# Transformer forward: grouped-query attention, routed expert feed-forward, gated attention unit

A Trainium2 kernel in raw Bass, and a series of changes to it. Each change is traced through the code, then its result is given.

The printed part of the first layer normalises x, projects it to queries, keys and values, and runs grouped-query attention over 32 query blocks per batch with eight key tiles each. Each engine has its own instruction stream, and counting semaphores are the only order between streams; most waits grow with the batch index b. PE transposes and multiplies into psum, ACT copies out of psum and takes exponentials, the vector engine handles statistics, maxima, the low part of the queries and residual adds, and Pool splits keys into high and low parts, makes the high part of the queries and accumulates exponentials. SP moves per-block operands with DMAs that wait on the counts of the engines that make or release them. Before the batch loop, PE also transposes 16 weight tiles into psum columns 2048 to 4095, and ACT copies them into wt for the later layers.

## The inputs

The reference program's inputs, by name, type and shape:

~~~text
L0_attn_x: float32 [2, 1024, 128]
L0_attn_ln_scale: float32 [128]
L0_attn_ln_bias: float32 [128]
L0_attn_Wq: float32 [128, 1024]
L0_attn_Wkv: float32 [128, 512]
L0_attn_qn_scale: float32 [64]
L0_attn_qn_bias: float32 [64]
L0_attn_kn_scale: float32 [64]
L0_attn_kn_bias: float32 [64]
L0_attn_Wout: float32 [1024, 128]
L0_ffn_W1: float32 [8, 128, 512]
L0_ffn_b1: float32 [8, 512]
L0_ffn_W2: float32 [8, 512, 128]
L0_ffn_b2: float32 [8, 128]
L0_ffn_Wr: float32 [128, 8]
L0_ffn_br: float32 [8]
L0_ffn_gamma: float32 [128]
L0_ffn_beta: float32 [128]
L1_attn_key_in: float32 [256, 4, 128]
L1_attn_value_in: float32 [256, 4, 128]
L1_attn_ln_g: float32 [128]
L1_attn_ln_b: float32 [128]
L1_attn_Wu: float32 [256, 128]
L1_attn_bu: float32 [256]
L1_attn_Wv: float32 [256, 128]
L1_attn_bv: float32 [256]
L1_attn_Wb: float32 [128, 128]
L1_attn_bb: float32 [128]
L1_attn_qqw: float32 [128]
L1_attn_qqb: float32 [128]
L1_attn_qkw: float32 [128]
L1_attn_qkb: float32 [128]
L1_attn_lqw: float32 [128]
L1_attn_lqb: float32 [128]
L1_attn_lkw: float32 [128]
L1_attn_lkb: float32 [128]
L1_attn_Wo: float32 [128, 256]
L1_attn_bo: float32 [128]
L1_attn_w_rel: float32 [127]
L1_ffn_w_gate: int32 [384, 128]
L1_ffn_w_up: int32 [384, 128]
L1_ffn_w_down: int32 [128, 384]
~~~

## The kernel

This version passes the check below. Parts that the changes do not touch are left out, as marked.

~~~python
from contextlib import ExitStack
import numpy as np
import concourse.bass as bass
from concourse import mybir
F32 = mybir.dt.float32
F32R = mybir.dt.float32r
I32 = mybir.dt.int32
U32 = mybir.dt.uint32
ALU = mybir.AluOpType
ACT = mybir.ActivationFunctionType
AX_X = mybir.AxisListType.X
P = 128
BATCH, SEQ, DIM = 2, 1024, 128
TILES = SEQ // P
HEADS, GROUPS, DH = 16, 4, 64
INNER, KV = HEADS * DH, GROUPS * DH
NORMED = HEADS + GROUPS
QKV = INNER + 2 * KV
EXPERTS, HID, TOP = 8, 512, 2
FT = HID // P
EH, S = 256, 128
UVB = 2 * EH + S
CHUNK = 64
HID1 = 384
HT = HID1 // P
SCALE1 = 1.0 / 127.0
LN_EPS, ATT_EPS = 1e-5, 1e-6
TURNED = HEADS // 2 + GROUPS
UNITS = 4
BLOCKS = HEADS // 2 * TILES // 2
BODY = 4
BODIES = BLOCKS // BODY
QB = 2 * P
KR = DH + UNITS
LATE = 4
FIRST = 1
T = 4
CW = T * P
CHUNKS = BATCH * TILES // T
PAIRED = [0, 2, 1, 3]
LNS = 4 * CHUNKS
W_UVB, W_O, W_GATE, W_UP, W_DOWN, W_TILES = 0, 5, 7, 10, 13, 16
def column(v):
    return v.rearrange("(p a) -> p a", a=1)
def row(v):
    return v.rearrange("(a n) -> a n", a=1)
def everywhere(v, parts=P):
    return v.partition_broadcast(parts)
def over_last(t, n):
    return t.unsqueeze(2).broadcast_to([t.shape[0], t.shape[1], n])
def over_mid(t, m):
    return t.unsqueeze(1).broadcast_to([t.shape[0], m, t.shape[1]])
def build(nc, a, turn, out):
    with ExitStack() as ctx:
        def sb(name, shape, dt=F32, where=ctx):
            return where.enter_context(nc.sbuf_tensor(name, shape, dt))
        def sem(name):
            return ctx.enter_context(nc.semaphore(name))
        psum = ctx.enter_context(nc.psum_tensor("psum", [P, 4096], F32))
# ... lines 60 to 78 left out
def first_layer(nc, a, xv, x, ident, wt, psum, sb, sem, c):
    with ExitStack() as own:
        def mine(name, shape, dt=F32):
            return sb(name, shape, dt, own)
        wqkv = mine("wqkv", [P, QKV])
        wmean = mine("wmean", [P, NORMED])
        wout = mine("wout", [P, HEADS // 2, DIM])
        aln_s = mine("aln_s", [P, 1])
        aln_b = mine("aln_b", [P, 1])
        qk_s = mine("qk_s", [P, 2])
        qk_o = mine("qk_o", [P, 2])
        st = mine("st", [P, BATCH, 4, TILES])
        hst = mine("hst", [P, 4, NORMED])
        qh = mine("qh", [P, HEADS // 2, SEQ], F32R)
        ql = mine("ql", [P, HEADS // 2, SEQ], F32R)
        kh = mine("kh", [P, GROUPS, SEQ], F32R)
        kl = mine("kl", [P, GROUPS, SEQ], F32R)
        vb = mine("vb", [P, GROUPS, TILES, DH])
        qs = [mine(f"qs{i}", [P, UNITS, P], F32R) for i in range(BODY)]
        qm = [mine(f"qm{i}", [P, UNITS, P], F32R) for i in range(BODY)]
        kg = mine("kg", [P, SEQ], F32R)
        kgl = mine("kgl", [P, SEQ], F32R)
        vg = mine("vg", [P, TILES, DH])
        PT = TILES * 2 * QB
        space = mine("space", [P, 12 * SEQ])
# ... lines 104 to 112 left out
        rawi = space[:, 9 * SEQ:9 * SEQ + (W_TILES - W_GATE) * P].bitcast(I32)
        at = 0
        spaces = []
        for size in (NORMED * DH, SEQ, TURNED * P, TURNED * P, TURNED * P, NORMED * DH, NORMED * DH):
            spaces.append(space[:, at:at + size])
            at += size
        hsq = spaces[0]
        xnt = spaces[1]
        qn = spaces[2][:, 0:INNER].rearrange("p (h d) -> p h d", d=DH)
        kn = spaces[2][:, INNER:].rearrange("p (g t d) -> p g t d", t=2, d=DH)
        t1 = [t.rearrange("p (h q) -> p h q", q=P) for t in spaces[3:5]]
        qk_raw = spaces[5:7]
        cen = [space[:, (3 + i) * SEQ:(4 + i) * SEQ].rearrange("p (j d) -> p j d", d=DIM) for i in range(BATCH)]
# ... lines 126 to 130 left out
        r_in = sem("r_in")
        ident_made = sem("ident_made")
        w_float = sem("w_float")
        w_turned = sem("w_turned")
        w_kept = sem("w_kept")
        dve_step = sem("dve_step")
        act_step = sem("act_step")
        pool_step = sem("pool_step")
        cen_made = sem("cen_made")
        sq_made = sem("sq_made")
        var_made = sem("var_made")
        root_made = sem("root_made")
        xn_made = sem("xn_made")
        xn_turned = sem("xn_turned")
        xnt_made = sem("xnt_made")
        w_centred = sem("w_centred")
        qkv_made = sem("qkv_made")
        hsq_made = sem("hsq_made")
        hvar_made = sem("hvar_made")
        hroot_made = sem("hroot_made")
        hsum = sem("hsum")
        raw_made = sem("raw_made")
        keep_made = sem("keep_made")
        kn_made = sem("kn_made")
        qn_made = sem("qn_made")
        v_made = sem("v_made")
        twin_made = sem("twin_made")
        qn_turned = sem("qn_turned")
        t1_keys_made = sem("t1_keys_made")
        t1_made = sem("t1_made")
        keys_high_made = sem("keys_high_made")
        high_made = sem("high_made")
        low_made = sem("low_made")
        keys_low_made = sem("keys_low_made")
        q_in = [sem(f"q_in{i}") for i in range(BODY)]
        k_in = [sem(f"k_in{i}") for i in range(4)]
        v_in = [sem(f"v_in{i}") for i in range(4)]
        scored = sem("scored")
        max_made = sem("max_made")
        max_turned = sem("max_turned")
        max_placed = sem("max_placed")
        key_scored = sem("key_scored")
        exp_made = sem("exp_made")
        pool_added = sem("pool_added")
        late_added = sem("late_added")
        pv_made = sem("pv_made")
# ... lines 177 to 193 left out
        for half in range(2):
            rows = slice(half * DH, (half + 1) * DH)
            mine_small += [(qk_s[rows, 0:1], column(a["L0_attn_qn_scale"])), (qk_s[rows, 1:2], column(a["L0_attn_kn_scale"])),
                           (qk_o[rows, 0:1], column(a["L0_attn_qn_bias"])), (qk_o[rows, 1:2], column(a["L0_attn_kn_bias"]))]
        N_RAW, N_SMALL = 7, len(mine_small)
# ... lines 199 to 203 left out
        def exists(beta, part, back):
            return {"first": beta >= back, "mid": True, "last": beta < back}[part]
        block = own.enter_context(nc.Block())
        @block.sync
        def _(sp):
            sp.dma_start(x[:, 0], xv[0]).then_inc(x_in[0], 16)
            sp.dma_start(x[:, 1], xv[1]).then_inc(x_in[1], 16)
            for dst, src in mine_small:
                sp.dma_start(dst, src).then_inc(c_in, 16)
            sp.dma_start(wqkv[:, 0:INNER], a["L0_attn_Wq"]).then_inc(w_in, 16)
            sp.dma_start(wqkv[:, INNER:QKV], a["L0_attn_Wkv"]).then_inc(w_in, 16)
            for dst, src in small:
                sp.dma_start(dst, src).then_inc(shared_in, 16)
            with sp.Fori(0, BATCH) as b:
                def load_q(i, beta, wait=True):
                    n = BODY * i + beta
                    to = beta % BODY
                    if wait:
                        sp.wait_ge(key_scored, (b * BLOCKS + n - BODY + 1) * TILES)
                    at = bass.ds(n * QB, QB)
                    for h in range(2):
                        rows, cols = slice(h * DH, (h + 1) * DH), slice(2 * h, 2 * h + 2)
                        high = qh[rows, :, :].bitcast(F32).rearrange("p h q -> p (h q)")[:, at]
                        low = ql[rows, :, :].bitcast(F32).rearrange("p h q -> p (h q)")[:, at]
                        for dst, src in ((qs[to][0:DH, cols, :], high), (qs[to][DH:P, cols, :], low), (qm[to][0:DH, cols, :], high)):
                            sp.dma_start(dst.rearrange("p u q -> p (u q)").bitcast(F32), src).then_inc(q_in[to], 16)
                def load_k(i, quarter, wait=True):
                    if wait:
                        sp.wait_ge(key_scored, (b * BLOCKS + BODY * i - 1) * TILES + 2 * quarter + 2)
                    at = slice(quarter * QB, (quarter + 1) * QB)
                    sp.dma_start(kg[:, at].bitcast(F32), kh[:, :, at].bitcast(F32)[:, bass.ds(i // 2, 1), :].rearrange("p g k -> p (g k)")).then_inc(k_in[quarter], 16)
                    sp.dma_start(kgl[0:KR, at].bitcast(F32), kl[0:KR, :, at].bitcast(F32)[:, bass.ds(i // 2, 1), :].rearrange("p g k -> p (g k)")).then_inc(k_in[quarter], 16)
                def load_v(i, quarter, wait=True):
                    if wait:
                        sp.wait_ge(pv_made, (b * BLOCKS + BODY * i - 1) * TILES + 2 * quarter + 2)
                    at = slice(2 * quarter, 2 * quarter + 2)
                    sp.dma_start(vg[:, at, :], vb[:, i // 2, at, :]).then_inc(v_in[quarter], 16)
                def body(i, last):
                    load_q(i, 2)
                    for quarter in range(4):
                        load_k(i, quarter)
                        if quarter:
                            load_v(i, quarter - 1)
                    load_q(i, 3)
                    load_v(i, 3)
                    if not last:
                        load_q(i, 4)
                        load_q(i, 5)
                for t in range(4):
                    for made in (keys_low_made, v_made):
                        sp.wait_ge(made, TILES * b + 2 * t + 2)
                    load_k(0, t, wait=False)
                    load_v(0, t, wait=False)
                    for made in (high_made, low_made):
                        sp.wait_ge(made, TILES * b + 2 * t + 2)
                    load_q(0, t, wait=False)
                load_q(0, 4)
                load_q(0, 5)
                with sp.Fori(1, BODIES - 1) as i:
                    body(i, last=False)
                body(BODIES - 1, last=True)
        @block.gpsimd
        def _(pool):
            pool.memset(ident[:, :], 0.0).then_inc(pool_step, 1)
            pool.memset(c["ones_square"][:, :], 1.0).then_inc(pool_step, 1)
            pool.wait_ge(pool_step, 1)
            pool.affine_select(out=ident[:, :], in_=ident[:, :], compare_op=ALU.not_equal, fill=1.0, base=0,
                               pattern=[[-1, P]], channel_multiplier=1).then_inc(ident_made, 1)
            with pool.Fori(0, BATCH) as b:
                def high(j):
                    at = slice(j * P, (j + 1) * P)
                    pool.wait_ge(t1_keys_made, TILES * b + j + 1)
                    pool.sem_inc(pool_step, 1)
                    pool.tensor_scalar(kh[:, :, at], t1[j % 2][:, HEADS // 2:, :], 1.0, 0.0, ALU.mult, ALU.add)\
                        .then_inc(keys_high_made, 1)
                    pool.wait_ge(keys_high_made, TILES * b + j + 1)
                    pool.tensor_tensor(kl[0:DH, :, at], t1[j % 2][0:DH, HEADS // 2:, :], kh[0:DH, :, at].bitcast(F32),
                                       ALU.subtract).then_inc(keys_low_made, 1)
                    pool.wait_ge(t1_made, TILES * b + j + 1)
                    pool.sem_inc(pool_step, 1)
                    pool.tensor_scalar(qh[:, :, at], t1[j % 2][:, 0:HEADS // 2, :], 1.0, 0.0, ALU.mult, ALU.add)\
                        .then_inc(high_made, 1)
                for j in range(TILES):
                    pool.wait_ge(kn_made, TILES * b + j + 1)
                    pool.sem_inc(pool_step, 1)
                    pool.tensor_scalar(kn[:, :, 1, :], kn[:, :, 0, :], 1.0, 0.0, ALU.mult, ALU.add).then_inc(twin_made, 1)
                    if j:
                        high(j - 1)
                high(TILES - 1)
                def slot(i, beta, part):
                    if not exists(beta, part, 1):
                        return
                    m = b * BLOCKS + BODY * i + beta - 1
                    par = (beta - 1) % 2
                    for kt in range(1, TILES if part != "last" else LATE):
                        pool.wait_ge(exp_made, m * TILES + kt + 1)
                        if kt == 1:
                            if exists(beta, part, 3):
                                pool.wait_ge(sums_made, m - 1)
                        else:
                            pool.wait_ge(pool_added, m * (TILES - 1) + kt - 1)
                        pool.tensor_tensor(acc[par], pt[par][:, 0, :] if kt == 1 else acc[par], pt[par][:, kt, :], ALU.add)\
                            .then_inc(pool_added, 1)
                for beta in range(BODY):
                    slot(0, beta, "first")
                with pool.Fori(1, BODIES) as i:
                    for beta in range(BODY):
                        slot(i, beta, "mid")
                slot(BODIES, 0, "last")
        @block.tensor
        def _(pe):
            pe.wait_ge(ident_made, 1)
            for b in range(BATCH):
                pe.wait_ge(xn_made, b + 1)
                for j in range(TILES):
                    last = pe.transpose(psum[:, b * SEQ + j * P:b * SEQ + (j + 1) * P], cen[b][:, j, :], ident[:, :])
                last.then_inc(xn_turned, 1)
            pe.wait_ge(r_in, 16 * N_RAW)
            pe.wait_ge(w_float, 1)
            for t in range(W_TILES):
                last = pe.transpose(psum[:, 2 * SEQ + t * P:2 * SEQ + (t + 1) * P], raw[:, t * P:(t + 1) * P], ident[:, :])
            last.then_inc(w_turned, 1)
            pe.wait_ge(w_kept, 1)
            pe.wait_ge(w_centred, 1)
            pe.wait_ge(keep_made, 1)
            with pe.Fori(0, BATCH) as b:
                def project(j):
                    if j:
                        pe.wait_ge(raw_made, TILES * b + j)
                        pe.wait_ge(v_made, TILES * b + j)
                    for n in range(QKV // 512):
                        last = pe.matmul(qkv[:, n * 512:(n + 1) * 512], xnt[:, j * P:(j + 1) * P],
                                         wqkv[:, n * 512:(n + 1) * 512], start=True, stop=True)
                    last.then_inc(qkv_made, 1)
                pe.wait_ge(xnt_made, b + 1)
                project(0)
                project(1)
                pe.wait_ge(x_added, FIRST + b * BLOCKS)
                for j in range(TILES):
                    if j + 2 < TILES:
                        project(j + 2)
                    pe.wait_ge(qn_made, TILES * b + j + 1)
                    if j:
                        pe.wait_ge(t1_made, TILES * b + j)
                    pe.wait_ge(twin_made, TILES * b + j + 1)
                    for h in range(TURNED):
                        last = pe.transpose(qnt[:, h * P:(h + 1) * P], spaces[2][:, h * P:(h + 1) * P], ident[:, :])
                    last.then_inc(qn_turned, 1)
                pe.wait_ge(t1_made, TILES * b + TILES)
                pe.wait_ge(keys_high_made, TILES * b + TILES)
                def unit_scores(i, beta, part, u):
# ... lines 355 to 361 left out
                    for half in range(2):
                        cols = slice(half * 512, half * 512 + 512)
                        last = pe.matmul(scores[u % 2][:, cols], qs[beta][:, u, :], kh[:, i // 2, cols], start=True, stop=True)
                    last.then_inc(scored, 1)
                def tile_scores(i, beta, part, kt):
# ... lines 367 to 371 left out
                    if not (part == "first" and beta == 1 and kt < 2):
                        pe.wait_ge(exp_made, m * TILES + kt - 1)
                    keys = slice(kt * P, (kt + 1) * P)
                    pe.matmul(key_scores[kt % 2], kg[:, keys], qs[to][:, :, :].rearrange("p u q -> p (u q)"), start=True, stop=False)
                    pe.matmul(key_scores[kt % 2], kgl[0:KR, keys], qm[to][0:KR, :, :].rearrange("p u q -> p (u q)"),
# ... lines 377 to 398 left out
                def turn_maxima(i, beta):
                    pe.wait_ge(max_made, (b * BLOCKS + BODY * i + beta + 1) * UNITS)
                    pe.matmul(scores[0][DH:KR, 0:P], nmx[:, :], ident[:, :], start=True, stop=True).then_inc(max_turned, 1)
                def project_out(i, beta):
                    m, par = b * BLOCKS + BODY * i + beta - 2, (beta - 2) % 2
# ... lines 404 to 408 left out
                def slot(i, beta, part):
                    for pair in range(TILES // 2):
                        both = (2 * pair, 2 * pair + 1)
                        if part != "last" and pair < UNITS // 2:
                            for u in both:
                                unit_scores(i, beta, part, u)
                        if exists(beta, part, 1):
                            for kt in both:
                                tile_scores(i, beta, part, kt)
                        back = 1 if pair else 2
                        if exists(beta, part, back):
                            for kt in both:
                                tile_values(i, beta, part, back, (kt - 2) % TILES)
                        if pair == 1 and exists(beta, part, 2):
                            sums(i, beta, part)
                        if pair == 2 and part != "last":
                            turn_maxima(i, beta)
                        if pair == 3 and exists(beta, part, 2):
                            project_out(i, beta)
# ... lines 428 to 435 left out
        def _(act):
# ... lines 437 to 446 left out
            for b in range(BATCH):
                act.wait_ge(var_made, b + 1)
                act.activation(st[:, b, 2, :], st[:, b, 1, :], ACT.Sqrt).then_inc(root_made, 1)
            act.wait_ge(c_in, 16 * N_SMALL)
            for b in range(BATCH):
                act.wait_ge(xn_turned, b + 1)
                act.activation((xnt, xkeep)[b], psum[:, b * SEQ:(b + 1) * SEQ], ACT.Identity, bias=aln_b[:, 0:1], scale=aln_s[:, 0:1])\
                   .then_inc((xnt_made, keep_made)[b], 1)
            act.wait_ge(w_turned, 1)
            act.activation(wt[:, 0:SEQ], psum[:, 2 * SEQ:3 * SEQ], ACT.Copy)
            act.activation(wt[:, SEQ:2 * SEQ], psum[:, 3 * SEQ:4 * SEQ], ACT.Copy).then_inc(w_kept, 1)
            with act.Fori(0, BATCH) as b:
                def scale(j):
                    act.wait_ge(qn_turned, TILES * b + j + 1)
                    if j >= 2:
                        act.wait_ge(high_made, TILES * b + j - 1)
                        act.wait_ge(low_made, TILES * b + j - 1)
                        act.wait_ge(keys_low_made, TILES * b + j - 1)
                    act.activation(t1[j % 2][:, HEADS // 2:, :].rearrange("p h q -> p (h q)"), qnt[:, HEADS // 2 * P:], ACT.Identity,
                                   bias=qk_o[:, 1:2], scale=qk_s[:, 1:2]).then_inc(t1_keys_made, 1)
                    act.activation(t1[j % 2][:, 0:HEADS // 2, :].rearrange("p h q -> p (h q)"), qnt[:, 0:HEADS // 2 * P], ACT.Identity,
                                   bias=qk_o[:, 0:1], scale=qk_s[:, 0:1]).then_inc(t1_made, 1)
                def out_of_psum(j):
                    act.wait_ge(qkv_made, TILES * b + j + 1)
                    if j >= 2:
                        act.wait_ge(qn_made, TILES * b + j - 1)
                    act.activation(qk_raw[j % 2], qkv[:, 0:NORMED * DH], ACT.Copy).then_inc(raw_made, 1)
                    act.activation(vb[:, :, j, :], qkv[:, NORMED * DH:QKV].rearrange("p (g d) -> p g d", d=DH), ACT.Copy).then_inc(v_made, 1)
                out_of_psum(0)
                for j in range(TILES):
                    act.wait_ge(raw_made, TILES * b + j + 1)
                    act.activation(hsq, qk_raw[j % 2], ACT.Square).then_inc(hsq_made, 1)
                    if j + 1 < TILES:
                        out_of_psum(j + 1)
                    act.wait_ge(hvar_made, TILES * b + j + 1)
                    act.activation(hst[:, 2, :], hst[:, 1, :], ACT.Sqrt).then_inc(hroot_made, 1)
                    if j:
                        scale(j - 1)
                scale(TILES - 1)
                def slot(i, beta, part):
                    if not exists(beta, part, 1):
                        return
                    m = b * BLOCKS + BODY * i + beta - 1
                    par = (beta - 1) % 2
                    for kt in range(TILES):
                        act.wait_ge(key_scored, m * TILES + kt + 1)
                        if exists(beta, part, 3):
                            if kt == 0:
                                act.wait_ge(pool_added, (m - 1) * (TILES - 1))
                            act.wait_ge(pv_made, (m - 2) * TILES + kt + 1)
                        act.activation(pt[par][:, kt, :], key_scores[kt % 2], ACT.Exp).then_inc(exp_made, 1)
                for beta in range(BODY):
                    slot(0, beta, "first")
                with act.Fori(1, BODIES) as i:
                    for beta in range(BODY):
                        slot(i, beta, "mid")
                slot(BODIES, 0, "last")
        @block.vector
        def _(dve):
            dve.memset(kl[DH:KR, :, :].bitcast(F32), 1.0)
            dve.sem_inc(x_added, FIRST)
            steps = 0
            for b in range(BATCH):
                xb = x[:, b, :, :]
                dve.wait_ge(x_in[b], 16)
                dve.tensor_reduce(st[:, b, 0, :], xb, AX_X, ALU.add).then_inc(dve_step, 1)
                dve.wait_ge(dve_step, steps + 1)
                dve.tensor_scalar(st[:, b, 0, :], st[:, b, 0, :], 1.0 / DIM, None, ALU.mult).then_inc(dve_step, 1)
                dve.wait_ge(dve_step, steps + 2)
                dve.tensor_tensor(cen[b], xb, over_last(st[:, b, 0, :], DIM), ALU.subtract).then_inc(cen_made, 1)
                steps += 2
            for b in range(BATCH):
# ... lines 519 to 521 left out
                dve.wait_ge(dve_step, steps)
                dve.tensor_scalar(st[:, b, 1, :], st[:, b, 1, :], (1.0 + ATT_EPS) / DIM, ATT_EPS * LN_EPS, ALU.mult, ALU.add).then_inc(var_made, 1)
            for b in range(BATCH):
                dve.wait_ge(root_made, b + 1)
                dve.reciprocal(st[:, b, 3, :], st[:, b, 2, :]).then_inc(dve_step, 1)
                steps += 1
                dve.wait_ge(dve_step, steps)
                dve.tensor_tensor(cen[b], cen[b], over_last(st[:, b, 3, :], DIM), ALU.mult).then_inc(xn_made, 1)
            dve.wait_ge(r_in, 16 * N_RAW)
            dve.tensor_scalar(raw[:, W_GATE * P:], rawi[:, :], SCALE1, None, ALU.mult).then_inc(w_float, 1)
            dve.wait_ge(w_in, 32)
            heads = wqkv[:, 0:NORMED * DH].rearrange("p (h d) -> p h d", d=DH)
            dve.tensor_reduce(wmean[:, :], heads, AX_X, ALU.add).then_inc(dve_step, 1)
            dve.wait_ge(dve_step, steps + 1)
            dve.tensor_scalar(wmean[:, :], wmean[:, :], 1.0 / DH, None, ALU.mult).then_inc(dve_step, 1)
            dve.wait_ge(dve_step, steps + 2)
            dve.tensor_tensor(heads, heads, over_last(wmean[:, :], DH), ALU.subtract).then_inc(w_centred, 1)
            dve.wait_ge(c_in, 16 * N_SMALL)
            dve.tensor_scalar(qk_s[:, 0:1], qk_s[:, 0:1], DH ** -0.5, None, ALU.mult).then_inc(dve_step, 1)
            dve.tensor_scalar(qk_o[:, 0:1], qk_o[:, 0:1], DH ** -0.5, None, ALU.mult).then_inc(dve_step, 1)
            dve.wait_ge(shared_in, 16 * len(small))
            dve.wait_ge(keep_made, 1)
            with dve.Fori(0, BATCH) as b:
                def low(j):
                    dve.wait_ge(high_made, TILES * b + j + 1)
                    dve.tensor_tensor(ql[:, :, j * P:(j + 1) * P], t1[j % 2][:, 0:HEADS // 2, :],
                                      qh[:, :, j * P:(j + 1) * P].bitcast(F32), ALU.subtract).then_inc(low_made, 1)
                for j in range(TILES):
                    n = TILES * b + j
                    dve.wait_ge(hsq_made, n + 1)
                    dve.tensor_reduce(hst[:, 0, :], hsq.rearrange("p (h d) -> p h d", d=DH), AX_X, ALU.add)\
                       .then_inc(hsum, 1)
                    dve.wait_ge(hsum, 2 * n + 1)
                    dve.tensor_scalar(hst[:, 1, :], hst[:, 0, :], 1.0 / DH, ATT_EPS, ALU.mult, ALU.add).then_inc(hvar_made, 1)
                    dve.wait_ge(hroot_made, n + 1)
                    dve.reciprocal(hst[:, 3, :], hst[:, 2, :]).then_inc(hsum, 1)
                    dve.wait_ge(hsum, 2 * n + 2)
                    if j:
                        dve.wait_ge(qn_turned, n)
                    dve.wait_ge(raw_made, n + 1)
                    heads_raw = qk_raw[j % 2].rearrange("p (h d) -> p h d", d=DH)
                    dve.tensor_tensor(kn[:, :, 0, :], heads_raw[:, HEADS:, :], over_last(hst[:, 3, HEADS:], DH), ALU.mult).then_inc(kn_made, 1)
                    dve.tensor_tensor(qn, heads_raw[:, 0:HEADS, :], over_last(hst[:, 3, 0:HEADS], DH), ALU.mult).then_inc(qn_made, 1)
                    if j >= 2:
                        low(j - 2)
                low(TILES - 2)
                def slot(i, beta, part):
                    n = b * BLOCKS + BODY * i + beta
                    def add(m, par):
                        dve.wait_ge(y_made, m + 1)
                        dve.wait_ge(x_added, FIRST + m)
                        c_at = (beta - 3) % BODY
                        at = x[:, b, 2 * c_at:2 * c_at + 2, :]
                        dve.tensor_tensor(at, at, outp[par][:, QB:2 * QB].rearrange("p (t d) -> p t d", d=DIM), ALU.add)\
                           .then_inc(x_added, 1)
                    if part != "last":
                        for u in range(UNITS):
                            dve.wait_ge(scored, n * UNITS + u + 1)
                            if u == 0 and not (part == "first" and beta == 0):
                                dve.wait_ge(max_turned, n)
                            dve.tensor_reduce(nmx[:, u:u + 1], scores[u % 2], AX_X, ALU.max, negate=True).then_inc(max_made, 1)
                            if u == 1 and exists(beta, part, 3):
                                add(n - 3, (beta - 3) % 2)
                    elif exists(beta, part, 3):
                        add(n - 3, (beta - 3) % 2)
                    if exists(beta, part, 2):
                        m, par = n - 2, (beta - 2) % 2
                        dve.wait_ge(sums_made, m + 1)
                        dve.reciprocal(rinv, outp[par][:, QB:2 * QB]).then_inc(rinv_made, 1)
                    if exists(beta, part, 2):
                        m, par = n - 2, (beta - 2) % 2
                        dve.wait_ge(rinv_made, m + 1)
                        dve.wait_ge(pv_made, (m + 1) * TILES)
                        if exists(beta, part, 4):
                            dve.wait_ge(y_made, m - 1)
                        dve.tensor_tensor(ot[par], outp[par][:, 0:QB], rinv, ALU.mult).then_inc(ot_made, 1)
                    if part != "last":
                        dve.wait_ge(max_turned, n + 1)
                        dve.tensor_tensor(qm[beta][DH:KR, :, :], over_mid(scores[0][DH:KR, 0:P], UNITS),
                                          over_last(ident[DH:KR, DH:KR], P), ALU.mult).then_inc(max_placed, 1)
                slot(0, 0, "first")
                low(TILES - 1)
# ... lines 604 to 612 left out
                for kt in range(LATE + 1, TILES):
                    dve.wait_ge(exp_made, m * TILES + kt + 1)
                    if kt > LATE + 1:
                        dve.wait_ge(late_added, b * (TILES - LATE - 2) + kt - LATE - 1)
                    if kt == TILES - 1:
                        dve.wait_ge(pool_added, m * (TILES - 1) + LATE - 1)
                    dve.tensor_tensor(late, tiles[:, LATE, :] if kt == LATE + 1 else late, tiles[:, kt, :], ALU.add)\
                       .then_inc(*((late_added, 1) if kt < TILES - 1 else (pool_added, TILES - LATE)))
                for beta in (1, 2):
                    slot(BODIES, beta, "last")
def rest(nc, a, x, ident, wt, psum, sb, sem, out, c, turn):
    gamma, beta, bo, ones, br, wr = c["gamma"], c["beta"], c["bo"], c["ones_square"], c["br"], c["wr"]
    with ExitStack() as own:
        def mine(name, shape, dt=F32):
            return sb(name, shape, dt, own)
# ... lines 628 to 701 left out
        UP = TOP * FT
        IN = UVB // P
        def batch_half(ch):
            return ch // 2, ch % 2
        def xc(ch):
            b, h = batch_half(ch)
            return x[:, b, T * h:T * (h + 1), :]
        def wide(m):
            return psum[:, (m % 4) * CW:(m % 4 + 1) * CW]
        def by_token(m):
            return psum[:, (4 + m % 2) * CW:(5 + m % 2) * CW]
        def other(m):
            return psum[:, (6 + m % 2) * CW:(7 + m % 2) * CW]
        FIRST_IN = CHUNKS * UP
        FIRST_PAIR = FIRST_IN + CHUNKS * IN
# ... lines 717 to 726 left out
        def wait_by_token(pe, m):
            if m >= 2:
                pe.wait_ge(token_out, m - 1)
        OTHER = ([("rows", n) for n in range(8)]
# ... lines 731 to 745 left out
        def _(sp):
            sp.dma_start(turn_q[:, :], turn).then_inc(turn_in, 16)
            for b in range(BATCH):
                sp.wait_ge(chosen_made, b + 1)
                es = [sp.value_load(chosen[0:1, b, k:k + 1], min_val=0, max_val=EXPERTS - 1) for k in range(TOP)]
                for k, e in enumerate(es):
                    sp.dma_start(w1s[:, b, k, :], a["L0_ffn_W1"][bass.ds(e, 1), :, :].rearrange("e d f -> d (e f)")).then_inc(up_in[b], 16)
                for k, e in enumerate(es):
                    sp.dma_start(b1s[:, b, k, :], a["L0_ffn_b1"][bass.ds(e, 1), :].rearrange("e (t f) -> f (e t)", f=P), allow_slow_non_contiguous=True).then_inc(b1_in[b], 16)
                for k, e in enumerate(es):
                    sp.dma_start(w2s[:, b, k, :, :], a["L0_ffn_W2"][bass.ds(e, 1), :, :].rearrange("e (t f) d -> f (e t) d", f=P)).then_inc(down_in[b], 16)
                    sp.dma_start(b2s[:, b, k, :], a["L0_ffn_b2"][bass.ds(e, 1), :]).then_inc(down_in[b], 16)
            for n, ch in enumerate(PAIRED):
                b, h = batch_half(ch)
                sp.wait_ge(x_final, n + 1)
                sp.dma_start(out[b].rearrange("(p j) d -> p j d", j=TILES)[:, T * h:T * (h + 1), :], xc(ch)).then_inc(stored, 16)
            sp.wait_ge(stored, 16 * CHUNKS)
        @block.gpsimd
        def _(pool):
            pool.memset(half_power[:, :], -0.5).then_inc(pool_step, 1)
            pool.wait_ge(pool_step, 1)
            roots = [0]
            def root(k, both=False):
                roots[0] += 1
                pool.wait_ge(var_made, roots[0])
                flat = inv[:, k, 0:2 if both else 1, :].rearrange("p s t -> p (s t)")
                pool.tensor_tensor(flat, flat, half_power[:, 0:2 * T if both else T], ALU.pow).then_inc(inv_made, 1)
            def shortcut(ch):
                b, h = batch_half(ch)
                k = 2 * CHUNKS + ch
                pool.wait_ge(rows_made, CHUNKS + ch + 1)
                pool.tensor_tensor(minus[:, ch, :], mv[:, k, :, 0], inv[:, k, 0, :], ALU.mult).then_inc(pool_step, 1)
                pool.tensor_tensor(xb[:, ch, :, :], xc(ch), over_mid(bo[:, :], T), ALU.add).then_inc(pool_step, 1)
                pool.wait_ge(pool_step, 1 + 4 * ch + 2)
                pool.tensor_scalar(minus[:, ch, :], minus[:, ch, :], -1.0, 0.0, ALU.mult, ALU.add).then_inc(pool_step, 1)
                pool.wait_ge(pool_step, 1 + 4 * ch + 3)
                for t in range(T):
                    last = pool.tensor_scalar(yb[:, t, :], xc(ch)[:, t, :], inv[:, k, 0, t:t + 1], minus[:, ch, t:t + 1], ALU.mult, ALU.add)
                last.then_inc(pool_step, 1)
                pool.wait_ge(pool_step, 1 + 4 * ch + 4)
                pool.tensor_tensor(xb[:, ch, :, :], xb[:, ch, :, :], yb[:, :, :], ALU.add).then_inc(short_made, 1)
            def products(h):
                pool.wait_ge(silu_made, (3 + h) * IN)
                if h:
                    pool.wait_ge(mix_made, 1)
                for n, (l, m) in ((1, (1, 0)), (2, (1, 1))):
                    last = pool.tensor_tensor(vu[:, n, :, :], uvb[:, 2 * m + h, 2:4, :], uvb[:, 2 * l + h, 0:2, :], ALU.mult)
                last.then_inc(vu_made, 1)
            for k in range(CHUNKS):
                root(k)
            for ch in range(CHUNKS):
                pool.tensor_tensor(xb[:, ch, :, :], xc(ch), over_mid(beta[:, :], T), ALU.add).then_inc(beta_added, 1)
            for ch in range(CHUNKS):
                root(CHUNKS + ch)
                root(2 * CHUNKS + ch, both=True)
                shortcut(ch)
            products(0)
            products(1)
            root(3 * CHUNKS)
            root(3 * CHUNKS + 1)
            root(3 * CHUNKS + 2)
            root(3 * CHUNKS + 3)
# ... lines 808 to 810 left out
            def next_other():
                wait_other(pe, others[0])
                others[0] += 1
                return other(others[0] - 1)
# ... lines 815 to 846 left out
            def turn_position(h):
                pe.wait_ge(heads_made, h + 1)
                pe.wait_ge(turn_in, 16)
                pe.matmul(next_other(), turn_q[:, :], heads[:, 1, 0, :], start=True, stop=True).then_inc(turned_q, 1)
            def gau_dots(h):
                for n in (0, 2, 1):
                    pe.wait_ge(prod_made, 3 * h + {0: 1, 2: 2, 1: 3}[n])
                    pe.matmul(next_other(), c["ones_square"][:, :], prod[:, n, :], start=True, stop=True).then_inc(dots_made, 1)
# ... lines 855 to 887 left out
            def spread(b):
                pe.wait_ge(wv_made, b + 1)
                pe.matmul(by_token(b)[:, P:P + TOP], ones[0:1, :], wv[:, b, 0:TOP], start=True, stop=True).then_inc(wb_spread, 1)
# ... lines 891 to 937 left out
        def _(act):
            def keep(n, ch, scale=None, bias=None, total=None):
                act.wait_ge(rows_turned, n + 1)
                at = other(OTHER.index(("rows", n)))
                if scale is None:
                    act.activation(turned[:, ch, :], at, ACT.Copy, **({} if total is None else dict(accum_out=total))).then_inc(rows_kept, 1)
                else:
                    act.activation(turned[:, ch, :], at, ACT.Identity, bias=bias, scale=scale).then_inc(rows_kept, 1)
            def gelu(ch):
                b = ch // 2
                for n in range(UP):
                    m = ch * UP + n
                    act.wait_ge(hid_made, m + 1)
                    if n == 0:
                        act.wait_ge(b1_in[b], 16 * TOP)
                        if ch >= 2:
                            act.wait_ge(ffn_made, ch - 1)
                    act.activation(hid[ch % 2][:, n, :], wide(m), ACT.Gelu, bias=b1s[:, b, n // FT, n % FT:n % FT + 1]).then_inc(gelu_made, 1)
            def silu(n, ch):
                for e in range(IN):
# ... lines 958 to 960 left out
            def relus(h):
                for i, n in enumerate((0, 2, 1)):
# ... lines 963 to 965 left out
                    act.activation(kern[:, n, :], other(OTHER.index(("dots", 4 * h + i + 1))), ACT.Relu, bias=c["rel"][:, n:n + 1],
                                   scale=1.0 / CHUNK).then_inc(relu_made, 1)
                act.wait_ge(relu_made, 3 * (h + 1))
                act.activation(kern[:, :, :], kern[:, :, :], ACT.Square).then_inc(kern_made, 1)
# ... lines 970 to 1003 left out
        def _(dve):
            steps = [0]
            def link(ins):
                steps[0] += 1
                ins.then_inc(step, 1)
                dve.wait_ge(step, steps[0])
            def moments(k, rows, eps, outer=0.0):
                for t in range(T):
                    last = dve.bn_stats(stats[:, k, t, :], rows[:, t, :])
# ... lines 1013 to 1025 left out
            def route(b):
# ... lines 1027 to 1030 left out
                link(dve.tensor_reduce(wv[:, b, 3:4], r[:, 0, :], AX_X, ALU.max))
                dve.tensor_scalar(r[:, 1, :], r[:, 0, :], wv[:, b, 3:4], None, ALU.subtract).then_inc(shifted, 1)
                dve.wait_ge(exp_made, b + 1)
                link(dve.reciprocal(wv[:, b, 2:3], wv[:, b, 2:3]))
                link(dve.tensor_scalar(r[:, 3, :], r[:, 2, :], wv[:, b, 2:3], None, ALU.mult))
                link(dve.max(r[:, 4, :], r[:, 3, :]))
                dve.max_index(chosen[:, b, :], r[:, 4, :], r[:, 3, :]).then_inc(chosen_made, 1)
                dve.tensor_tensor(r[:, 5, 0:1], r[:, 4, 1:2], r[:, 4, 0:1], ALU.subtract).then_inc(shifted, 1)
                dve.wait_ge(exp_w, b + 1)
                link(dve.tensor_scalar(r[:, 6, 1:2], r[:, 6, 0:1], 1.0, None, ALU.add))
# ... lines 1041 to 1084 left out
            def gau_same(h):
                dve.wait_ge(heads_made, h + 1)
                dve.tensor_tensor(prod[:, 0, :], heads[:, 0, 0, :], heads[:, 0, 1, :], ALU.mult).then_inc(prod_made, 1)
                dve.tensor_tensor(prod[:, 2, :], heads[:, 1, 0, :], heads[:, 1, 1, :], ALU.mult).then_inc(prod_made, 1)
            def gau_cross(h):
                dve.wait_ge(turned_q, h + 1)
                dve.tensor_tensor(prod[:, 1, :], other(OTHER.index(("turned_q", 4 * h))), heads[:, 0, 1, :], ALU.mult).then_inc(prod_made, 1)
                link(dve.tensor_tensor(vu[:, 0, :, :], uvb[:, h, 2:4, :], uvb[:, h, 0:2, :], ALU.mult))
# ... lines 1093 to 1111 left out
            def last_rows(n):
                normalise(3 * CHUNKS + n, xc(PAIRED[n]), PAIRED[n])
# ... lines 1114 to 1119 left out
            def after_gates(n):
                for k in range(HT):
                    gate_times_up(n, k)
            def final(n):
                dve.wait_ge(down_made, n + 1)
                dve.tensor_tensor(xc(PAIRED[n]), by_token(n).rearrange("p (t d) -> p t d", d=DIM), xc(PAIRED[n]), ALU.add)\
                   .then_inc(x_final, 1)
# ... lines 1127 to 1171 left out
_OUTS = [((BATCH, SEQ, DIM), "float32")]
# ... lines 1173 to 1182 left out
def kernel(**inputs):
# ... lines 1184 to 1187 left out
    for name, value in inputs.items():
        v = np.ascontiguousarray(value)
        arrays[f"in_{name}"] = v
        args[name] = nc.dram_tensor(f"in_{name}", v.shape, mybir.dt.from_np(v.dtype), kind="ExternalInput").ap()
    arrays["turn"] = turn_of_position_1()
    turn = nc.dram_tensor("turn", (S, S), F32, kind="ExternalInput").ap()
    shape, dtype = _OUTS[0]
    out = nc.dram_tensor("out_0", shape, mybir.dt.from_np(np.dtype(dtype)), kind="ExternalOutput").ap()
# ... lines 1196 to 1199 left out
~~~

## The check

Each version is built for the chip and then run in the instruction-level simulator with its race detector on. The run must end, and the outputs must be finite and agree with the reference within bounds. A version can fail by a data race (a PSUM bank conflict among them), a semaphore race, a deadlock, NaN or inf, wrong values, a read of memory that it has not written, or a refusal by the build. The simulator fills memory that was never written with NaN and refuses most reads of bytes that still belong to an earlier tile.

## Change 1, to the kernel above

This one passes the check and is taken as given; a later change starts from it.

~~~diff
--- before.py
+++ after.py
@@ -32,7 +32,7 @@
 BODIES = BLOCKS // BODY
 QB = 2 * P
 KR = DH + UNITS
-LATE = 4
+LATE = 5
 FIRST = 1
 T = 4
 CW = T * P
@@ -88,7 +88,8 @@
         qk_s = mine("qk_s", [P, 2])
         qk_o = mine("qk_o", [P, 2])
         st = mine("st", [P, BATCH, 4, TILES])
-        hst = mine("hst", [P, 4, NORMED])
+        hst = mine("hst", [P, 3, NORMED])
+        eps = mine("eps", [P, 1])
         qh = mine("qh", [P, HEADS // 2, SEQ], F32R)
         ql = mine("ql", [P, HEADS // 2, SEQ], F32R)
         kh = mine("kh", [P, GROUPS, SEQ], F32R)
@@ -146,9 +147,9 @@
         w_centred = sem("w_centred")
         qkv_made = sem("qkv_made")
         hsq_made = sem("hsq_made")
-        hvar_made = sem("hvar_made")
         hroot_made = sem("hroot_made")
         hsum = sem("hsum")
+        hinv_made = sem("hinv_made")
         raw_made = sem("raw_made")
         keep_made = sem("keep_made")
         kn_made = sem("kn_made")
@@ -269,6 +270,9 @@
             pool.wait_ge(pool_step, 1)
             pool.affine_select(out=ident[:, :], in_=ident[:, :], compare_op=ALU.not_equal, fill=1.0, base=0,
                                pattern=[[-1, P]], channel_multiplier=1).then_inc(ident_made, 1)
+            pool.wait_ge(ident_made, 1)
+            pool.memset(kl[DH:KR, :, :].bitcast(F32), 1.0).then_inc(pool_step, 1)
+            pool.wait_ge(pool_step, 3)
             with pool.Fori(0, BATCH) as b:
                 def high(j):
                     at = slice(j * P, (j + 1) * P)
@@ -323,7 +327,6 @@
             for t in range(W_TILES):
                 last = pe.transpose(psum[:, 2 * SEQ + t * P:2 * SEQ + (t + 1) * P], raw[:, t * P:(t + 1) * P], ident[:, :])
             last.then_inc(w_turned, 1)
-            pe.wait_ge(w_kept, 1)
             pe.wait_ge(w_centred, 1)
             pe.wait_ge(keep_made, 1)
             with pe.Fori(0, BATCH) as b:
@@ -478,8 +481,8 @@
                     act.activation(hsq, qk_raw[j % 2], ACT.Square).then_inc(hsq_made, 1)
                     if j + 1 < TILES:
                         out_of_psum(j + 1)
-                    act.wait_ge(hvar_made, TILES * b + j + 1)
-                    act.activation(hst[:, 2, :], hst[:, 1, :], ACT.Sqrt).then_inc(hroot_made, 1)
+                    act.wait_ge(hsum, TILES * b + j + 1)
+                    act.activation(hst[:, 1, :], hst[:, 0, :], ACT.Sqrt, bias=eps[:, 0:1], scale=1.0 / DH).then_inc(hroot_made, 1)
                     if j:
                         scale(j - 1)
                 scale(TILES - 1)
@@ -503,7 +506,7 @@
                 slot(BODIES, 0, "last")
         @block.vector
         def _(dve):
-            dve.memset(kl[DH:KR, :, :].bitcast(F32), 1.0)
+            dve.memset(eps[:, :], ATT_EPS)
             dve.sem_inc(x_added, FIRST)
             steps = 0
             for b in range(BATCH):
@@ -551,17 +554,15 @@
                     dve.wait_ge(hsq_made, n + 1)
                     dve.tensor_reduce(hst[:, 0, :], hsq.rearrange("p (h d) -> p h d", d=DH), AX_X, ALU.add)\
                        .then_inc(hsum, 1)
-                    dve.wait_ge(hsum, 2 * n + 1)
-                    dve.tensor_scalar(hst[:, 1, :], hst[:, 0, :], 1.0 / DH, ATT_EPS, ALU.mult, ALU.add).then_inc(hvar_made, 1)
                     dve.wait_ge(hroot_made, n + 1)
-                    dve.reciprocal(hst[:, 3, :], hst[:, 2, :]).then_inc(hsum, 1)
-                    dve.wait_ge(hsum, 2 * n + 2)
+                    dve.reciprocal(hst[:, 2, :], hst[:, 1, :]).then_inc(hinv_made, 1)
+                    dve.wait_ge(hinv_made, n + 1)
                     if j:
                         dve.wait_ge(qn_turned, n)
                     dve.wait_ge(raw_made, n + 1)
                     heads_raw = qk_raw[j % 2].rearrange("p (h d) -> p h d", d=DH)
-                    dve.tensor_tensor(kn[:, :, 0, :], heads_raw[:, HEADS:, :], over_last(hst[:, 3, HEADS:], DH), ALU.mult).then_inc(kn_made, 1)
-                    dve.tensor_tensor(qn, heads_raw[:, 0:HEADS, :], over_last(hst[:, 3, 0:HEADS], DH), ALU.mult).then_inc(qn_made, 1)
+                    dve.tensor_tensor(kn[:, :, 0, :], heads_raw[:, HEADS:, :], over_last(hst[:, 2, HEADS:], DH), ALU.mult).then_inc(kn_made, 1)
+                    dve.tensor_tensor(qn, heads_raw[:, 0:HEADS, :], over_last(hst[:, 2, 0:HEADS], DH), ALU.mult).then_inc(qn_made, 1)
                     if j >= 2:
                         low(j - 2)
                 low(TILES - 2)
~~~

## Change 2, to the kernel above

This one passes the check and is taken as given; a later change starts from it.

~~~diff
--- before.py
+++ after.py
@@ -269,6 +269,9 @@
             pool.wait_ge(pool_step, 1)
             pool.affine_select(out=ident[:, :], in_=ident[:, :], compare_op=ALU.not_equal, fill=1.0, base=0,
                                pattern=[[-1, P]], channel_multiplier=1).then_inc(ident_made, 1)
+            pool.wait_ge(ident_made, 1)
+            pool.memset(kl[DH:KR, :, :].bitcast(F32), 1.0).then_inc(pool_step, 1)
+            pool.wait_ge(pool_step, 3)
             with pool.Fori(0, BATCH) as b:
                 def high(j):
                     at = slice(j * P, (j + 1) * P)
@@ -323,7 +326,6 @@
             for t in range(W_TILES):
                 last = pe.transpose(psum[:, 2 * SEQ + t * P:2 * SEQ + (t + 1) * P], raw[:, t * P:(t + 1) * P], ident[:, :])
             last.then_inc(w_turned, 1)
-            pe.wait_ge(w_kept, 1)
             pe.wait_ge(w_centred, 1)
             pe.wait_ge(keep_made, 1)
             with pe.Fori(0, BATCH) as b:
@@ -338,6 +340,7 @@
                 pe.wait_ge(xnt_made, b + 1)
                 project(0)
                 project(1)
+                pe.wait_ge(w_kept, 1)
                 pe.wait_ge(x_added, FIRST + b * BLOCKS)
                 for j in range(TILES):
                     if j + 2 < TILES:
@@ -503,7 +506,6 @@
                 slot(BODIES, 0, "last")
         @block.vector
         def _(dve):
-            dve.memset(kl[DH:KR, :, :].bitcast(F32), 1.0)
             dve.sem_inc(x_added, FIRST)
             steps = 0
             for b in range(BATCH):
~~~

## Change 3, to the kernel above

~~~diff
--- before.py
+++ after.py
@@ -269,6 +269,8 @@
             pool.wait_ge(pool_step, 1)
             pool.affine_select(out=ident[:, :], in_=ident[:, :], compare_op=ALU.not_equal, fill=1.0, base=0,
                                pattern=[[-1, P]], channel_multiplier=1).then_inc(ident_made, 1)
+            pool.memset(kl[DH:KR, :, :].bitcast(F32), 1.0).then_inc(pool_step, 1)
+            pool.wait_ge(pool_step, 3)
             with pool.Fori(0, BATCH) as b:
                 def high(j):
                     at = slice(j * P, (j + 1) * P)
~~~

The change adds a Pool memset of kl[DH:KR] to 1.0 after the affine_select, with a wait for pool_step to reach 3, and leaves the vector engine's memset of kl in place. Two things are to be checked: whether pool_step reaches 3 only once the new memset is complete, and whether the two engines' writes to kl[DH:KR] are ordered against each other.

Ahead of that wait, `pool_step` is raised by three Pool memsets: the one of `ident`, the one of `c["ones_square"]` and the new one, one each. `pool.wait_ge(pool_step, 3)` therefore passes only when the new memset is complete. The `affine_select` between them raises `ident_made` instead, and no Pool line ahead of the new memset waits for that.

The vector engine's memset of `kl[DH:KR, :, :]` carries no `then_inc`, and Pool waits on nothing from that engine here. The two writes are unordered, which is a fault even though both store 1.0.

Another fault is met earlier, as the Pool memset issues and before it writes `kl`. The `affine_select` covers 128 partitions, so Q7 core 4 writes partitions 64–79. The memset's four rows start at partition 64, so they are partitions 0 to 3 counted from its own start; if the cores are dealt out in that count, its write there falls to core 0. The Trainium skill's "GPSIMD Engine Reference" says that a core starts the next Pool instruction once its own share is done. Core 0 can then write into those 16 partitions, though in another tensor, while core 4 still does, which the check counts as a data race.

Verdict: it fails with a data race.

Result: the version failed with a data race.

~~~text
RaceCondition: Serialization hazard (Pool instruction with Q7 core 4 writing SBUF partitions 64-79 then Pool instruction with Q7 core 0 writing SBUF partitions 64-79): the earlier instruction is Pool instruction #8 and engine Pool is only synchronized with Pool instructions through #5 when the current instruction issues; two Q7 cores both reading, or both writing, the same 16 SBUF partitions at the same time can corrupt data and hang the Pool engine (seen on trn2 hardware). Make the Pool engine wait for the earlier instruction's completion before it issues the current one.
Earlier instruction:
[cut]
~~~

## Change 4, on top of change 2

~~~diff
--- before.py
+++ after.py
@@ -340,7 +340,6 @@
                 pe.wait_ge(xnt_made, b + 1)
                 project(0)
                 project(1)
-                pe.wait_ge(w_kept, 1)
                 pe.wait_ge(x_added, FIRST + b * BLOCKS)
                 for j in range(TILES):
                     if j + 2 < TILES:
~~~

The change removes PE's wait on w_kept after project(1), so that PE no longer waits on that semaphore in first_layer's shown code. Two things are to be checked: whether the qkv writes of project(0) stay clear of the psum that ACT copies into wt, and whether the waits on raw_made and qn_made order the transposes into qnt after both of those copies.

In front of `project(0)` PE waits for `w_centred`, `keep_made` and `xnt_made`. For the first batch ACT raises the last two ahead of its copies into `wt`, and the vector engine raises the first. The deleted `pe.wait_ge(w_kept, 1)` stood behind both `project(0)` and `project(1)`, so in the first batch it held the matmuls of neither. Which psum columns `qkv` covers is not touched, and the deletion takes no order from `project(0)`.

`project(1)` asks for `raw_made` 1 in the first batch. That count comes from the `qk_raw` copy in `out_of_psum(0)`, which ACT issues after both copies into `wt`. The Trainium skill's page "PSUM — Partial Sum Buffer" calls ScalarE's queue strict FIFO, the ground on which `w_kept`, carried by the second copy alone, also stood for the first. The transposes into `qnt` come after `project(1)` in PE's stream. They also wait for `qn_made` 1, and the vector engine raises it behind its own `dve.wait_ge(raw_made, n + 1)`. Everything the deleted line held is still behind both copies.

Verdict: it passes the check.

Result: the version passed the check.

## Change 5, on top of change 1

~~~diff
--- before.py
+++ after.py
@@ -32,7 +32,7 @@
 BODIES = BLOCKS // BODY
 QB = 2 * P
 KR = DH + UNITS
-LATE = 5
+LATE = 4
 FIRST = 1
 T = 4
 CW = T * P
@@ -341,6 +341,7 @@
                 pe.wait_ge(xnt_made, b + 1)
                 project(0)
                 project(1)
+                pe.wait_ge(w_kept, 1)
                 pe.wait_ge(x_added, FIRST + b * BLOCKS)
                 for j in range(TILES):
                     if j + 2 < TILES:
~~~

The change sets LATE back to 4 and adds a PE wait on w_kept after project(1) in the batch loop. Two things are to be checked: whether the increments of pool_added and late_added from Pool and the vector engine match their waits at this LATE, and whether ACT's copies into wt are complete before PE first overwrites the psum they read.

At `LATE` 4 Pool's closing slot runs kt 1, 2 and 3 and raises `pool_added` by one each. The vector engine runs kt 5, 6 and 7: 5 and 6 raise `late_added`, and 7 raises `pool_added` by `TILES - LATE`, which is 4. Three and four make the 7 that each block owes. The `late_added` waits are `b * 2 + 1` at kt 6 and `b * 2 + 2` at kt 7, against two increments per batch. At kt 7 the wait for `m * 7 + 3` covers Pool's three. Pool sums tiles 0 to 3 and the vector engine 4 to 7, each once.

The copies read psum columns 2048 to 4095, and the second raises `w_kept`. The new wait puts `project(2)`, the transposes into `qnt` and all scores behind them. `project(1)` already waits for `raw_made` 1, which ACT raises behind both copies on a strict FIFO queue. The new wait is therefore met when PE reaches it, in both batches. `project(0)` keeps the waits of the version it starts from, and a wait behind it removes no order.

Verdict: it passes the check.

Result: the version passed the check.
